# A change to a kernel

A Trainium2 kernel in Tile for eight cores. Each change is traced through the code before it is run; then its result is given, and at the end why.

## The inputs

From the reference program:

~~~python
kernel_name = 'mk_adaln_d1_jaxref_r4_f8030c'
_drawn_inputs = setup_float32
def setup_float32(seed: int=0):
    np.random.seed(seed)
    _w = jnp.asarray
    def _L0_attn_setup():
        import jax, jax.numpy as jnp
        import numpy as np
        BATCH, SEQ, D_MODEL, D_STATE = (4, 1024, 512, 256)
        key = jax.random.key(0)
        kx, kb, kc = jax.random.split(key, 3)
        x = jax.random.normal(kx, (BATCH, SEQ, D_MODEL), dtype=jnp.float32)
        B = jax.random.normal(kb, (D_STATE, D_MODEL), dtype=jnp.float32) * 0.01
        C = jax.random.normal(kc, (D_MODEL, D_STATE), dtype=jnp.float32) * 0.01
        D = jnp.zeros((D_MODEL,), dtype=jnp.float32)
        return {'x': x, 'B': B, 'C': C, 'D': D}
    _L0_attn_in = _L0_attn_setup()
    def _L0_ffn_setup():
        import jax, jax.numpy as jnp
        import numpy as np
        E = 8
        K = 2
        DIM = 512
        INTER = 352
        N_SHARED = 2
        STD = 0.02
        key = jax.random.key(0)
        ks = jax.random.split(key, 9)
        B, S = (2, 512)
        return {'x': jax.random.normal(ks[0], (B, S, DIM), dtype=jnp.float32), 'gate_w': jax.random.normal(ks[1], (E, DIM), dtype=jnp.float32) * STD, 'router_bias': jnp.zeros((E,), dtype=jnp.float32), 'W1': jax.random.normal(ks[2], (E, DIM, INTER), dtype=jnp.float32) * STD, 'W3': jax.random.normal(ks[3], (E, DIM, INTER), dtype=jnp.float32) * STD, 'W2': jax.random.normal(ks[4], (E, INTER, DIM), dtype=jnp.float32) * STD, 'sw1': jax.random.normal(ks[5], (N_SHARED * INTER, DIM), dtype=jnp.float32) * STD, 'sw3': jax.random.normal(ks[6], (N_SHARED * INTER, DIM), dtype=jnp.float32) * STD, 'sw2': jax.random.normal(ks[7], (DIM, N_SHARED * INTER), dtype=jnp.float32) * STD}
    _L0_ffn_in = _L0_ffn_setup()
    _L0_c = _w((lambda *s: np.random.randn(*s).astype(np.float32) * 0.05)(1, 512))
    _L0_wmod = _w((lambda *s: np.random.randn(*s).astype(np.float32) * 0.05)(512, 6 * 512) * 512 ** (-0.5))
    _d = {'L0_attn_x': _L0_attn_in['x'], 'L0_attn_B': _L0_attn_in['B'], 'L0_attn_C': _L0_attn_in['C'], 'L0_attn_D': _L0_attn_in['D'], 'L0_ffn_gate_w': _L0_ffn_in['gate_w'], 'L0_ffn_router_bias': _L0_ffn_in['router_bias'], 'L0_ffn_W1': _L0_ffn_in['W1'], 'L0_ffn_W3': _L0_ffn_in['W3'], 'L0_ffn_W2': _L0_ffn_in['W2'], 'L0_ffn_sw1': _L0_ffn_in['sw1'], 'L0_ffn_sw3': _L0_ffn_in['sw3'], 'L0_ffn_sw2': _L0_ffn_in['sw2'], 'L0_c': _L0_c, 'L0_wmod': _L0_wmod}
    _x0 = _d['L0_attn_x']
    _d['L0_attn_x'] = jax.random.normal(jax.random.fold_in(jax.random.key(0), 1), (1, 2048, 512), dtype=_x0.dtype)
    del _x0
    return _d
def setup_float32(seed=0):
    import zlib
    import numpy as np
    out = dict(_drawn_inputs(seed))
    spreads = {'L0_attn_D': (0.0, 0.325), 'L0_ffn_router_bias': (0.0, 0.8)}
    factors = {'L0_attn_B': 6.532,
     'L0_attn_C': 6.521,
     'L0_ffn_gate_w': 8.0,
     'L0_ffn_W1': 7.96,
     'L0_ffn_W3': 7.806,
     'L0_ffn_W2': 7.794,
     'L0_ffn_sw1': 3.999,
     'L0_ffn_sw3': 3.911,
     'L0_ffn_sw2': 3.904}
    for name, (base, spread) in spreads.items():
        noise = np.random.default_rng([zlib.crc32(name.encode()), seed]).standard_normal(out[name].shape)
        drawn = base * np.exp(spread * noise) if base else spread * noise
        out[name] = jnp.asarray(drawn.astype(out[name].dtype))
    for name, factor in factors.items():
        out[name] = (out[name] * factor).astype(out[name].dtype)
    return out
def setup_inputs():
    return {k: jnp.asarray(v).astype(jnp.bfloat16) for k, v in setup_float32(0).items()}
~~~

## The kernel

This version passes the check below.

~~~python
from concourse import mybir
import concourse.bass as bass
from concourse.libnrt import PhysicalAddress, get_dma_mask_from_physical, logical_to_physical_core_id
BF = mybir.dt.bfloat16
F32 = mybir.dt.float32
I32 = mybir.dt.int32
ACT = mybir.ActivationFunctionType
ALU = mybir.AluOpType
PE = mybir.EngineType.PE
ENGINES = {PE, mybir.EngineType.Activation, mybir.EngineType.DVE, mybir.EngineType.SP}
G8 = [list(range(8))]
T = 256
D = 512
E = 8
HID = 352
SH = 704
MO = (0, 128, 224)
def input_shard_spec():
    every = ("core_a", "core_b", "hbm")
    return {"L0_attn_x": (None, every, None), "L0_wmod": (None, every)}
def kernel(tc, ins, outs):
    nc = tc.nc
    v, s, g, pe = nc.vector, nc.scalar, nc.gpsimd, nc.tensor
    out = outs[0]
    with (
        tc.sbuf_pool(name="keep", bufs=1) as K,
        tc.sbuf_pool(name="work", bufs=3) as W,
        tc.psum_pool(name="ps", bufs=1) as PS,
        tc.manual_schedule(engines=ENGINES),
    ):
        banks = [PS.tile([128, 512], F32, name=f"bank{i}") for i in range(8)]
        def f2(i):
            return banks[i][:].rearrange("p (i f) -> p i f", i=2)
        def b4(i):
            return banks[i][:].bitcast(BF).rearrange("p (c f) -> p c f", c=4)
        c_sb = K.tile([128, 4], BF, name="c_sb")
        wm = K.tile([128, 4, 384], BF, name="wm")
        x_sb = K.tile([128, 2, D], BF, name="x_sb")
        b_sb = K.tile([128, 2, D], BF, name="b_sb")
        cc_sb = K.tile([128, 4, 256], BF, name="cc_sb")
        d_row = K.tile([4, 128], BF, name="d_row")
        gw_sb = K.tile([8, D], BF, name="gw_sb")
        rb_bc = K.tile([128, E], BF, name="rb_bc")
        sw1 = K.tile([128, 6, D], BF, name="sw1")
        sw3 = K.tile([128, 6, D], BF, name="sw3")
        sw2 = K.tile([128, 4, SH], BF, name="sw2")
        w1 = [K.tile([128, 4, HID], BF, name=f"w1_{e}") for e in range(E)]
        w3 = [K.tile([128, 4, HID], BF, name=f"w3_{e}") for e in range(E)]
        w2 = [K.tile([128, 3, D], BF, name=f"w2_{e}") for e in range(E)]
        ident = K.tile([128, 128], BF, name="ident")
        ones = K.tile([128, 128], BF, name="ones")
        upper = K.tile([128, 128], BF, name="upper")
        iota_r = K.tile([128, 256], BF, name="iota_r")
        iota_c = K.tile([128, 2], F32, name="iota_c")
        mhalf = K.tile([128, 2], F32, name="mhalf")
        warm = K.tile([128, 2], F32, name="warm")
        s.dma_start(out=c_sb[:], in_=ins["L0_c"][0].rearrange("(p k) -> p k", k=4))
        nc.sync.dma_start(out=wm[:], in_=ins["L0_wmod"][:, :].rearrange("(p k) n -> p k n", k=4))
        v.memset(warm[:], 0.0)
        s.activation(warm[:, 0:1], warm[:, 1:2], ACT.Sigmoid)
        nc.sync.dma_start(out=x_sb[:], in_=ins["L0_attn_x"][0].rearrange("(a p) d -> p a d", p=128))
        nc.sync.dma_start(out=b_sb[:], in_=ins["L0_attn_B"][:, :].rearrange("(a p) d -> p a d", p=128))
        nc.sync.dma_start(out=cc_sb[:], in_=ins["L0_attn_C"][:, :].rearrange("(a p) d -> p a d", p=128))
        s.dma_start(out=gw_sb[:], in_=ins["L0_ffn_gate_w"][:, :])
        s.dma_start(out=d_row[:], in_=ins["L0_attn_D"][:].rearrange("(c p) -> c p", p=128))
        s.dma_start(out=rb_bc[:], in_=ins["L0_ffn_router_bias"][:].unsqueeze(0).to_broadcast([128, E]))
        v.memset(ident[:], 0.0)
        g.affine_select(out=ident[:], in_=ident[:], compare_op=ALU.not_equal, fill=1.0, base=0, pattern=[[-1, 128]], channel_multiplier=1)
        v.memset(ones[:], 1.0)
        v.memset(mhalf[:], -0.5)
        g.affine_select(out=upper[:], in_=ones[:], compare_op=ALU.is_gt, fill=0.0, base=0, pattern=[[1, 128]], channel_multiplier=-1)
        g.iota(iota_r[:], pattern=[[1, 256]], base=1, channel_multiplier=0, allow_small_or_imprecise_dtypes=True)
        g.iota(iota_c[:], pattern=[[128, 2]], base=1, channel_multiplier=1, allow_small_or_imprecise_dtypes=True)
        v.memset(banks[0][:], 0.0)
        for e in range(E):
            v.memset(w2[e][0:32, 2, :], 0.0)
        def spin(n):
            for _ in range(n):
                pe.matmul(banks[7][:, 0:128], ones[:], ones[:], start=True, stop=True)
        sg = K.tile([128, 4], F32, name="sg")
        scf = K.tile([128, 4], F32, name="scf")
        sc = K.tile([128, 4, 2], BF, name="sc")
        s.activation(sg[:], c_sb[:], ACT.Sigmoid)
        v.tensor_tensor(scf[:], sg[:], c_sb[:], ALU.mult)
        v.tensor_copy(sc[:, :, 0], scf[:])
        v.tensor_tensor(sc[:, :, 1], scf[:], sc[:, :, 0], ALU.subtract)
        spin(24)
        mp = banks[0][:, 0:6].rearrange("p (q i) -> p q i", i=2)
        for q in range(3):
            for k in range(4):
                pe.matmul(mp[:, q, :], wm[:, k, q * 128:(q + 1) * 128], sc[:, k, :], start=(k == 0), stop=(k == 3))
        mine = K.tile([128, 3], F32, name="mine")
        mods = K.tile([128, 8, 3], F32, name="mods")
        v.tensor_reduce(mine[:], mp[:], mybir.AxisListType.X, ALU.add)
        with tc.collective(replica_groups=G8, shared_outs=[mods[:]], sems=1) as cc:
            (recv,) = cc.sems
            inc = cc.remote_dma_broadcast_einops(mods[:], mine[:], remote_sem=recv, repeat="R p f -> S p R f")
            cc.wait_inc(recv, inc, acquire=[mods[:]])
        st1 = K.tile([128, 2, 6], F32, name="st1")
        mv1 = K.tile([128, 2, 2], F32, name="mv1")
        rs1 = K.tile([128, 2], F32, name="rs1")
        nm1 = K.tile([128, 2], F32, name="nm1")
        xf = K.tile([128, 2, D], F32, name="xf")
        xhi = K.tile([128, 2, D], BF, name="xhi")
        xlo = K.tile([128, 2, D], BF, name="xlo")
        def rstd(js, mv, rs, nm):
            v.tensor_scalar(rs[:, js], mv[:, js, 1], 1e-5, None, ALU.add)
            g.tensor_tensor(rs[:, js], rs[:, js], mhalf[:, js], ALU.pow)
            v.scalar_tensor_tensor(nm[:, js], mv[:, js, 0], -1.0, rs[:, js], ALU.mult, ALU.mult)
        hold = v.bn_stats(st1[:, 0, :], x_sb[:, 0, :])
        v.bn_stats(st1[:, 1, :], x_sb[:, 1, :])
        for j in range(2):
            v.bn_aggr(mv1[:, j, :], st1[:, j, :])
        rstd(slice(0, 2), mv1, rs1, nm1)
        def after(dma, inst):
            tc.add_manual_dep(dma.ins, inst.ins.name, mybir.DependencyInfo(mybir.DependencyClass.Sync, mybir.DependencyReason.DATA), reason="the broadcast first")
        for t, n in ((sw1, "L0_ffn_sw1"), (sw3, "L0_ffn_sw3")):
            q = nc.sync.dma_start(out=t[:, 0:5, :], in_=ins[n][0:640, :].rearrange("(a p) d -> p a d", p=128))
            if t is sw1:
                after(q, hold)
            nc.sync.dma_start(out=t[0:64, 5, :], in_=ins[n][640:704, :])
        nc.sync.dma_start(out=sw2[:], in_=ins["L0_ffn_sw2"][:, :].rearrange("(a p) h -> p a h", p=128))
        for e in range(E):
            nc.sync.dma_start(out=w1[e][:], in_=ins["L0_ffn_W1"][e].rearrange("(c p) h -> p c h", p=128))
            nc.sync.dma_start(out=w3[e][:], in_=ins["L0_ffn_W3"][e].rearrange("(c p) h -> p c h", p=128))
        for e in range(E):
            nc.sync.dma_start(out=w2[e][:, 0:2, :], in_=ins["L0_ffn_W2"][e, 0:256, :].rearrange("(c p) d -> p c d", p=128))
            nc.sync.dma_start(out=w2[e][32:128, 2, :], in_=ins["L0_ffn_W2"][e, 256:352, :])
        def flip(i, src, js=(0, 1)):
            pt = b4(i)
            for j in js:
                for c in range(4):
                    pe.transpose(pt[:, c, j * 128:(j + 1) * 128], src[:, j, c * 128:(c + 1) * 128], ident[:])
            return pt
        bT = K.tile([128, 4, 256], BF, name="bT")
        spin(8)
        s.copy(bT[:], flip(1, b_sb))
        gwT = K.tile([128, 4, E], BF, name="gwT")
        d_f = K.tile([128, 4], F32, name="d_f")
        pt = banks[0][:, 16:64].bitcast(BF)
        for c in range(4):
            pe.transpose(pt[:, c * E:(c + 1) * E], gw_sb[:, c * 128:(c + 1) * 128], ident[0:8, 0:8])
        pe.transpose(pt[:, 32:36], d_row[:], ident[0:4, 0:4])
        v.tensor_copy(gwT[:], pt[:, 0:32].rearrange("p (c e) -> p c e", c=4))
        v.tensor_copy(d_f[:], pt[:, 32:36])
        cT = K.tile([128, 2, D], BF, name="cT")
        pt = banks[2][:].bitcast(BF).rearrange("p (n d) -> p n d", n=2)
        for n in range(2):
            for c in range(4):
                pe.transpose(pt[:, n, c * 128:(c + 1) * 128], cc_sb[:, c, n * 128:(n + 1) * 128], ident[:])
        for j in range(2):
            v.tensor_scalar(xhi[:, j, :], x_sb[:, j, :], mv1[:, j, 0:1], rs1[:, j:j + 1], ALU.subtract, ALU.mult)
            s.activation(xf[:, j, :], x_sb[:, j, :], ACT.Identity, bias=nm1[:, j:j + 1], scale=rs1[:, j:j + 1])
        v.tensor_copy(cT[:], pt)
        xhiT = K.tile([128, 4, T], BF, name="xhiT")
        xloT = K.tile([128, 4, T], BF, name="xloT")
        xcT = K.tile([128, 4, T], BF, name="xcT")
        v.tensor_copy(xhiT[:], flip(3, xhi))
        for j in range(2):
            v.tensor_tensor(xlo[:, j, :], xf[:, j, :], xhi[:, j, :], ALU.subtract)
        dD = K.tile([128, 4, 128], BF, name="dD")
        for c in range(4):
            v.tensor_scalar(dD[:, c, :], ident[:], d_f[:, c:c + 1], None, ALU.mult)
        parts = (xhiT, xcT, xloT)
        pr = f2(5)
        def pre(i):
            for n in range(2):
                for c in range(4):
                    pe.matmul(pr[:, n, :], bT[:, c, n * 128:(n + 1) * 128], parts[i][:, c, :], start=(i == 0 and c == 0 and n == 0), stop=(i == 2 and c == 3), skip_group_check=True)
        def skip(i):
            for j in range(2):
                for c in range(4):
                    pe.matmul(banks[6 + j][:, c * 128:(c + 1) * 128], parts[i][:, c, j * 128:(j + 1) * 128], dD[:, c, :], start=(i == 0 and c == 0), stop=False, skip_group_check=True)
        pre(0)
        m6 = mods[:].rearrange("p r f -> p (r f)").rearrange("p (j c) -> p j c", c=4)
        for c in range(4):
            if c < 3:
                v.tensor_scalar(xcT[:, c, :], xhiT[:, c, :], m6[:, 1, c:c + 1], m6[:, 0, c:c + 1], ALU.mult, ALU.add)
            else:
                s.activation(xcT[:, c, :], xhiT[:, c, :], ACT.Identity, bias=m6[:, 0, c:c + 1], scale=m6[:, 1, c:c + 1])
        s.copy(xloT[:], flip(4, xlo))
        skip(0)
        pre(1)
        pre(2)
        swT = [K.tile([128, 4, SH], BF, name=f"swT{i}") for i in range(2)]
        def turn13(i, c, bk, copy):
            pt = banks[bk][:].bitcast(BF)
            t = (sw1, sw3)[i]
            for a in range(6):
                hp = 128 if a < 5 else 64
                pe.transpose(pt[:, a * 128:a * 128 + hp], t[0:hp, a, c * 128:(c + 1) * 128], ident[0:hp, 0:hp])
            copy(swT[i][:, c, :], pt[:, 0:SH])
        sw2T = K.tile([128, 6, D], BF, name="sw2T")
        def turn2(a, bk, copy):
            pt = banks[bk][:].bitcast(BF).rearrange("p (i d) -> p i d", i=2)
            for i in range(2):
                hp = 128 if a + i < 5 else 64
                for c in range(4):
                    pe.transpose(pt[0:hp, i, c * 128:(c + 1) * 128], sw2[:, c, (a + i) * 128:(a + i) * 128 + hp], ident[:])
            if a < 4:
                copy(sw2T[:, a:a + 2, :], pt)
            else:
                copy(sw2T[:, 4, :], pt[:, 0, :])
                copy(sw2T[0:64, 5, :], pt[0:64, 1, :])
        skip(1)
        skip(2)
        sgn = K.tile([128, 2, 4], F32, name="sgn")
        gab = K.tile([128, 2, 4], F32, name="gab")
        gh = K.tile([128, 2, 2, 4], BF, name="gh")
        v.tensor_scalar(sgn[:], m6[:, 2::3, :], 0.0, 2.0, ALU.is_ge, ALU.mult)
        v.scalar_tensor_tensor(gab[:], m6[:, 2::3, :], -1.0, m6[:, 2::3, :], ALU.mult, ALU.max)
        v.tensor_scalar(gab[:], gab[:], 0.25, None, ALU.max)
        v.scalar_tensor_tensor(gab[:], sgn[:], -1.0, gab[:], ALU.add, ALU.mult)
        v.tensor_copy(gh[:, 0], gab[:])
        v.tensor_tensor(gh[:, 1], gab[:], gh[:, 0], ALU.subtract)
        g_bc = K.tile([128, 2, D], F32, name="g_bc")
        def spread(i, bk):
            for c in range(4):
                for h in range(2):
                    pe.matmul(banks[bk][:, c * 128:(c + 1) * 128], gh[:, h, i, c:c + 1].to_broadcast([128, 128]), ident[:], start=(h == 0), stop=(h == 1))
            s.copy(g_bc[:, i, :], banks[bk][:])
        stf = K.tile([128, 2, T], F32, name="stf")
        shi = K.tile([128, 2, T], BF, name="shi")
        slo = K.tile([128, 2, T], BF, name="slo")
        for n in range(2):
            s.activation(stf[:, n, :], pr[:, n, :], ACT.Tanh)
            v.tensor_copy(shi[:, n, :], stf[:, n, :])
            v.tensor_tensor(slo[:, n, :], stf[:, n, :], shi[:, n, :], ALU.subtract)
        spread(0, 1)
        turn13(0, 0, 2, s.copy)
        turn13(0, 1, 3, v.tensor_copy)
        one_c = K.tile([128, 4], F32, name="one_c")
        gmf = K.tile([128, 4, E], F32, name="gmf")
        gm = K.tile([128, 2, 4, E], BF, name="gm")
        sbp = K.tile([128, 2, 4], BF, name="sbp")
        x1 = K.tile([128, 2, D], F32, name="x1")
        st2 = K.tile([128, 2, 6], F32, name="st2")
        mv2 = K.tile([128, 2, 2], F32, name="mv2")
        rs2 = K.tile([128, 2], F32, name="rs2")
        nm2 = K.tile([128, 2], F32, name="nm2")
        for j in range(2):
            for n in range(2):
                for i, st in enumerate((shi, slo)):
                    pe.matmul(banks[6 + j][:], st[:, n, j * 128:(j + 1) * 128], cT[:, n, :], start=False, stop=(i == 1 and n == 1), skip_group_check=True)
        turn13(0, 2, 4, s.copy)
        turn13(0, 3, 5, s.copy)
        spread(1, 1)
        for c in range(4):
            turn13(1, c, 2 + c, s.copy if c < 3 else v.tensor_copy)
        for j in range(2):
            v.tensor_tensor(x1[:, j, :], banks[6 + j][:], g_bc[:, 0, :], ALU.mult)
            v.tensor_tensor(x1[:, j, :], x1[:, j, :], x_sb[:, j, :], ALU.add)
            v.bn_stats(st2[:, j, :], x1[:, j, :])
            v.bn_aggr(mv2[:, j, :], st2[:, j, :])
            rstd(slice(j, j + 1), mv2, rs2, nm2)
        v.tensor_scalar(one_c[:], m6[:, 4, :], 1.0, None, ALU.add)
        v.tensor_tensor(gmf[:], gwT[:], one_c[:].unsqueeze(2).to_broadcast([128, 4, E]), ALU.mult)
        v.tensor_copy(gm[:, 0], gmf[:])
        v.tensor_tensor(gm[:, 1], gmf[:], gm[:, 0], ALU.subtract)
        v.tensor_copy(sbp[:, 0, :], m6[:, 3, :])
        v.tensor_tensor(sbp[:, 1, :], m6[:, 3, :], sbp[:, 0, :], ALU.subtract)
        x2f, x2hi, x2lo, x2hiT, x2loT = xf, xhi, xlo, xhiT, xloT
        for j in range(2):
            s.activation(x2f[:, j, :], x1[:, j, :], ACT.Identity, bias=nm2[:, j:j + 1], scale=rs2[:, j:j + 1])
            v.tensor_scalar(x2hi[:, j, :], x1[:, j, :], mv2[:, j, 0:1], rs2[:, j:j + 1], ALU.subtract, ALU.mult)
        for j in range(2):
            v.tensor_tensor(x2lo[:, j, :], x2f[:, j, :], x2hi[:, j, :], ALU.subtract)
        turn2(0, 2, s.copy)
        turn2(2, 3, s.copy)
        turn2(4, 4, s.copy)
        h2T = K.tile([128, 4, T], BF, name="h2T")
        pt = flip(5, x2hi)
        for c in range(4):
            if c % 2 == 0:
                v.tensor_scalar(h2T[:, c, :], pt[:, c, :], one_c[:, c:c + 1], m6[:, 3, c:c + 1], ALU.mult, ALU.add)
            else:
                s.activation(h2T[:, c, :], pt[:, c, :], ACT.Identity, bias=m6[:, 3, c:c + 1], scale=one_c[:, c:c + 1])
        v.tensor_copy(x2hiT[:], pt)
        s.copy(x2loT[:], flip(6, x2lo))
        ss = K.tile([128, 6, T], BF, name="ss")
        sls = {}
        def up(a):
            hp = 128 if a < 5 else 64
            p = f2(1 + a)
            for i in range(2):
                for c in range(4):
                    pe.matmul(p[0:hp, i, :], swT[i][:, c, a * 128:a * 128 + hp], h2T[:, c, :], start=(c == 0), stop=(c == 3))
        def up_silu(a):
            hp = 128 if a < 5 else 64
            sls[a] = W.tile([128, T], BF, name="sl")
            s.activation(sls[a][0:hp, :], f2(1 + a)[0:hp, 0, :], ACT.Silu)
        def up_mul(a):
            hp = 128 if a < 5 else 64
            v.tensor_tensor(ss[0:hp, a, :], sls.pop(a)[0:hp, :], f2(1 + a)[0:hp, 1, :], ALU.mult)
        scores = K.tile([128, 2, E], F32, name="scores")
        lg = banks[0][:, 64:64 + 16].rearrange("p (j e) -> p j e", j=2)
        up(0)
        up(1)
        for j in range(2):
            tj = slice(j * 128, (j + 1) * 128)
            ops = []
            for c in range(4):
                ops += [(sbp[:, h, c:c + 1].to_broadcast([128, 128]), gwT[:, c, :]) for h in range(2)]
            for c in range(4):
                ops += [(x2hiT[:, c, tj], gm[:, 0, c, :]), (x2hiT[:, c, tj], gm[:, 1, c, :])]
            for c in range(4):
                ops += [(x2loT[:, c, tj], gm[:, 0, c, :])]
            for q, (l, r) in enumerate(ops):
                pe.matmul(lg[:, j, :], l, r, start=(q == 0), stop=(q == len(ops) - 1))
        s.activation(scores[:], lg, ACT.Sigmoid)
        s.activation(warm[:, 0:1], scores[:, 0, 0:1], ACT.Silu)
        sel = K.tile([128, 2, E], F32, name="sel")
        top = K.tile([128, 2, 8], F32, name="top")
        mask = K.tile([128, 2, E], F32, name="mask")
        maskb = K.tile([128, 2, E], BF, name="maskb")
        gates = K.tile([128, 2, E], F32, name="gates")
        gateb = K.tile([128, 2, E], BF, name="gateb")
        den = K.tile([128, 2], F32, name="den")
        posm = K.tile([128, 2, E], F32, name="posm")
        posb = K.tile([128, 2, E], BF, name="posb")
        v.tensor_tensor(sel[:], scores[:], rb_bc[:].unsqueeze(1).to_broadcast([128, 2, E]), ALU.add)
        for j in range(2):
            v.max(top[:, j, :], sel[:, j, :])
        for j in range(2):
            v.tensor_scalar(mask[:, j, :], sel[:, j, :], top[:, j, 1:2], None, ALU.is_ge)
        v.tensor_copy(maskb[:], mask[:])
        up(2)
        up(3)
        p = banks[0][:, 96:112].rearrange("p (j e) -> p j e", j=2)
        pc = banks[0][:, 128:136]
        for j in range(2):
            pe.matmul(pc, ones[:], maskb[:, j, :], start=(j == 0), stop=(j == 1))
        pe.matmul(p[:, 0, :], upper[:], maskb[:, 0, :], start=True, stop=True)
        pe.matmul(p[:, 1, :], ones[:], maskb[:, 0, :], start=True, stop=False)
        pe.matmul(p[:, 1, :], upper[:], maskb[:, 1, :], start=False, stop=True)
        up_silu(0)
        up_silu(1)
        up_mul(0)
        cnt = K.tile([1, 3, E], I32, name="cnt")
        cntf = K.tile([1, 2, E], F32, name="cntf")
        v.tensor_scalar(cnt[:, 0, :], pc[0:1, :], 1.0, None, ALU.max)
        v.scalar_tensor_tensor(posm[:], p, 1.0, mask[:], ALU.add, ALU.mult)
        for i, lim in enumerate((0.0, 128.0)):
            v.tensor_scalar(cntf[:, i, :], pc[0:1, :], lim, 255.0, ALU.is_gt, ALU.mult)
        v.tensor_scalar(cnt[:, 1:3, :], cntf[:], 1.0, None, ALU.add)
        PT = K.tile([128, 2, E, 256], BF, name="PT")
        def onehot(e):
            for j in range(2):
                v.tensor_scalar(PT[:, j, e, :], iota_r[:], posm[:, j, e:e + 1], None, ALU.is_equal)
        onehot(0)
        up_mul(1)
        for a in (2, 3):
            up_silu(a)
            up_mul(a)
        up(4)
        up(5)
        h2 = K.tile([128, 2, D], BF, name="h2")
        pt = banks[7][:].bitcast(BF).rearrange("p (j d) -> p j d", j=2)
        for j in range(2):
            for c in range(4):
                pe.transpose(pt[:, j, c * 128:(c + 1) * 128], h2T[:, c, j * 128:(j + 1) * 128], ident[:])
        s.copy(h2[:], pt)
        for a in (4, 5):
            up_silu(a)
        onehot(1)
        for a in (4, 5):
            up_mul(a)
        v.tensor_copy(posb[:], posm[:])
        v.tensor_tensor(gates[:], scores[:], mask[:], ALU.mult)
        v.tensor_reduce(den[:], gates[:], mybir.AxisListType.X, ALU.add)
        v.tensor_scalar(den[:], den[:], 1e-12, None, ALU.max)
        v.reciprocal(den[:], den[:])
        for j in range(2):
            v.tensor_scalar(gateb[:, j, :], gates[:, j, :], den[:, j:j + 1], None, ALU.mult)
        _, regs = nc.values_load_multi_w_load_instructions(
            cnt[:].rearrange("o a e -> o (a e)"), engines=(PE,), min_val=1, max_val=256,
            skip_runtime_bounds_check_because="clamped to 1..256 on the Vector engine: a count of 256 tokens, or 1 / 256")
        shp = []
        for i in range(3 * E):
            a = pe.shape_register(i)
            pe.move_shape([a], [[(1, regs[i])]])
            shp.append(a)
        n_sh, y_sh = shp[0:E], (shp[E:2 * E], shp[2 * E:])
        ring = {"l": list(range(7)), "n": 0}
        def nb():
            b = ring["l"][ring["n"] % len(ring["l"])]
            ring["n"] += 1
            return b
        accs = [7, None]
        def shared2(dh):
            for a in range(6):
                hp = 128 if a < 5 else 64
                for t in range(2):
                    pe.matmul(f2(accs[dh])[:, t, :], ss[0:hp, a, t * 128:(t + 1) * 128], sw2T[0:hp, a, dh * 256:dh * 256 + 256], start=(a == 0 and t == 0), stop=False, skip_group_check=True)
        posbc = x2f[:].rearrange("p j d -> p (j d)").bitcast(BF).rearrange("p (e t) -> p e t", e=E)
        S = K.tile([128, 2, E, T], BF, name="S")
        gslot = K.tile([128, E, 2], F32, name="gslot")
        def slots(e2):
            p = f2(nb())
            for i in range(2):
                for j in range(2):
                    pe.matmul(p[:, i, j * 128:(j + 1) * 128], posb[:, j, 2 * e2 + i:2 * e2 + i + 1].to_broadcast([128, 128]), ident[:], start=True, stop=True)
            es = slice(2 * e2, 2 * e2 + 2)
            s.copy(posbc[:, es, :], p)
            for j in range(2):
                v.tensor_scalar(S[:, j, es, :], posbc[:, es, :], iota_c[:, j:j + 1], None, ALU.is_equal)
        se = []
        for t in (sw1, sw3):
            flat = t[:].rearrange("p a d -> p (a d)")
            se += [flat[:, i * 768:(i + 1) * 768].rearrange("p (m n) -> p m n", m=3) for i in range(4)]
        hgs = {}
        def gather(e):
            hg = hgs[e] = W.tile([128, 4, 256], BF, name="hg")
            for c2 in range(2):
                p = f2(nb())
                for i in range(2):
                    c = 2 * c2 + i
                    for j in range(2):
                        pe.matmul(p[:, i, :].shape_from_register(n_sh[e]), h2[:, j, c * 128:(c + 1) * 128], PT[:, j, e, :].shape_from_register(n_sh[e]), start=(j == 0), stop=(j == 1))
                (v.tensor_copy if c2 else s.copy)(hg[:, 2 * c2:2 * c2 + 2, :], p)
        def expand(e):
            hg = hgs[e]
            for m in range(3):
                p = f2(nb())
                for i, w in enumerate((w1, w3)):
                    for c in range(4):
                        pe.matmul(p[:, i, :].shape_from_register(n_sh[e]), w[e][:, c, MO[m]:MO[m] + 128], hg[:, c, :].shape_from_register(n_sh[e]), start=(c == 0), stop=(c == 3))
                sl = W.tile([128, 256], BF, name="sl")
                s.activation(sl[:], p[:, 0, :], ACT.Silu)
                v.tensor_tensor(se[e][:, m, :], sl[:], p[:, 1, :], ALU.mult)
        gather(0)
        gather(1)
        shared2(0)
        onehot(2)
        for e in range(E):
            expand(e)
            if e + 2 < E:
                gather(e + 2)
            if e + 3 < E:
                onehot(e + 3)
            if 1 <= e < 5:
                slots(e - 1)
        pbk = nb()
        p = banks[pbk][:, 0:16].rearrange("p (e j) -> p e j", j=2)
        for e in range(E):
            for j in range(2):
                for i in range(2):
                    pe.matmul(p[:, e, j:j + 1], PT[:, i, e, j * 128:(j + 1) * 128], gateb[:, i, e:e + 1], start=(i == 0), stop=(i == 1))
        v.tensor_copy(gslot[:], p)
        accs[1] = nb()
        shared2(1)
        order = [nb() for _ in range(6)]
        ring["l"], ring["n"] = [b for b in order if b != accs[1]], 0
        ys = {}
        def contract(dh, e):
            ds = slice(dh * 256, dh * 256 + 256)
            y = ys[dh, e] = W.tile([128, 2, 256], BF, name="y", bufs=6)
            p = f2(nb())
            for j in range(2):
                for k in range(3):
                    pe.matmul(p[:, j, :].shape_from_register(y_sh[j][e]), se[e][:, k, j * 128:(j + 1) * 128], w2[e][:, k, ds].shape_from_register(y_sh[j][e]), start=(k == 0), stop=(k == 2))
            s.activation(y[:, 0, :], p[:, 0, :], ACT.Copy, scale=gslot[:, e, 0:1])
            v.tensor_scalar(y[:, 1, :], p[:, 1, :], gslot[:, e, 1:2], None, ALU.mult)
        def combine(dh, e):
            y = ys.pop((dh, e))
            for j in range(2):
                for t in range(2):
                    pe.matmul(f2(accs[dh])[:, t, :].shape_from_register(y_sh[j][e]), S[:, j, e, t * 128:(t + 1) * 128], y[:, j, :].shape_from_register(y_sh[j][e]), start=False, stop=(e == 7 and j == 1), skip_group_check=True)
        def send(dh):
            ds = slice(dh * 256, dh * 256 + 256)
            fin = K.tile([128, 2, 256], BF, name=f"fin{dh}")
            for t in range(2):
                tmp = W.tile([128, 256], F32, name="tmp")
                v.tensor_tensor(tmp[:], f2(accs[dh])[:, t, :], g_bc[:, 1, ds], ALU.mult)
                v.tensor_tensor(fin[:, t, :], tmp[:], x1[:, t, ds], ALU.add)
            rows = out[0, :, ds].rearrange("(r t p) d -> p (r t) d", r=8, p=128)
            got = every[dh]
            for arm in tc.SwitchCoreId([mybir.EngineType.Pool, mybir.EngineType.SP]):
                rank = arm.logical % 8
                phys = [logical_to_physical_core_id(arm.logical - rank + r, arm.node_id_4, trn_type="TRN2") for r in range(8)]
                lanes = [get_dma_mask_from_physical(p, phys[0]) for p in phys]
                if rank:
                    to = PhysicalAddress.from_phys(phys[0], node_id=arm.node_id_4)
                    cc.remote_dma(got[:, rank - 1].rearrange("p t f -> p (t f)"), fin[:].rearrange("p t f -> p (t f)"), remote_sem=cc.sems[dh], pid=to.pnc, routing_id=to.rid, dma_engine_mask=lanes[rank])
                else:
                    if dh == 0:
                        cc.wait_entry_barrier(synchronizes=[got[:]])
                    nc.sync.dma_start(out=rows[:, 0:2, :], in_=fin[:])
                    cc.wait_inc(cc.sems[dh], sum(m.bit_count() for m in lanes[1:]), acquire=[got[:]])
                    nc.sync.dma_start(out=rows[:, 2:16, :], in_=got[:].rearrange("p r t d -> p (r t) d"))
        every = [K.tile([128, 7, 2, 256], BF, name=f"every{dh}") for dh in range(2)]
        cc_cm = tc.collective(replica_groups=G8, shared_outs=[t[:] for t in every], sems=2)
        cc = cc_cm.__enter__()
        steps = [(dh, e) for dh in range(2) for e in range(E)]
        AHEAD = 4
        for st in steps[:AHEAD]:
            contract(*st)
        for i, st in enumerate(steps):
            if i + AHEAD < len(steps):
                contract(*steps[i + AHEAD])
            combine(*st)
            if st[1] == E - 1:
                send(st[0])
        cc_cm.__exit__(None, None, None)
~~~

## The check

Each version is built for the chip and then run in the instruction-level simulator with its race detector on. The run must end, and the outputs must be finite and agree with the reference within bounds. A version can fail by a data race, a semaphore race, a deadlock, NaN or inf, wrong values, a read of memory that it has not written, or a refusal by the build. The simulator fills memory that was never written with NaN and refuses most reads of bytes that still belong to an earlier tile. Tile gives a tile its slot at its first write; tiles of one tag take their slots in the order in which the code first writes them, while other ready work may be reordered; a deadlock over slots is found when the kernel is built. The race detector takes semaphore waits and drains, with what follows from them, as order. Queue order serves between TensorE's matmuls and transposes, except in the row-tile case below; on another engine it does not order a compute instruction's write after an earlier compute instruction's read, whatever the distance. It also counts as data races, when nothing orders them, two engines on one PSUM bank and 32-partition quadrant, reads included; two matmuls from different row tiles of one tiling mode into one bank and quadrant; and two Pool instructions in which different Q7 cores both read or both write the same 16 partitions, the cores being counted from each operand's start partition. A wait on an engine's compute instruction covers its earlier compute instructions. Most reads of SBUF or PSUM bytes last written under another tensor's name are refused, padding included.

## Change 1, to the kernel above

~~~diff
--- before.py
+++ after.py
@@ -103,15 +103,16 @@
         xf = K.tile([128, 2, D], F32, name="xf")
         xhi = K.tile([128, 2, D], BF, name="xhi")
         xlo = K.tile([128, 2, D], BF, name="xlo")
-        def rstd(js, mv, rs, nm):
+        def rstd(js, mv, rs):
             v.tensor_scalar(rs[:, js], mv[:, js, 1], 1e-5, None, ALU.add)
             g.tensor_tensor(rs[:, js], rs[:, js], mhalf[:, js], ALU.pow)
+        def shift(js, mv, rs, nm):
             v.scalar_tensor_tensor(nm[:, js], mv[:, js, 0], -1.0, rs[:, js], ALU.mult, ALU.mult)
         hold = v.bn_stats(st1[:, 0, :], x_sb[:, 0, :])
         v.bn_stats(st1[:, 1, :], x_sb[:, 1, :])
         for j in range(2):
             v.bn_aggr(mv1[:, j, :], st1[:, j, :])
-        rstd(slice(0, 2), mv1, rs1, nm1)
+        rstd(slice(0, 2), mv1, rs1)
         def after(dma, inst):
             tc.add_manual_dep(dma.ins, inst.ins.name, mybir.DependencyInfo(mybir.DependencyClass.Sync, mybir.DependencyReason.DATA), reason="the broadcast first")
         for t, n in ((sw1, "L0_ffn_sw1"), (sw3, "L0_ffn_sw3")):
@@ -143,24 +144,39 @@
         pe.transpose(pt[:, 32:36], d_row[:], ident[0:4, 0:4])
         v.tensor_copy(gwT[:], pt[:, 0:32].rearrange("p (c e) -> p c e", c=4))
         v.tensor_copy(d_f[:], pt[:, 32:36])
+        dD = K.tile([128, 4, 128], BF, name="dD")
+        for c in range(4):
+            v.tensor_scalar(dD[:, c, :], ident[:], d_f[:, c:c + 1], None, ALU.mult)
         cT = K.tile([128, 2, D], BF, name="cT")
         pt = banks[2][:].bitcast(BF).rearrange("p (n d) -> p n d", n=2)
         for n in range(2):
             for c in range(4):
                 pe.transpose(pt[:, n, c * 128:(c + 1) * 128], cc_sb[:, c, n * 128:(n + 1) * 128], ident[:])
-        for j in range(2):
-            v.tensor_scalar(xhi[:, j, :], x_sb[:, j, :], mv1[:, j, 0:1], rs1[:, j:j + 1], ALU.subtract, ALU.mult)
-            s.activation(xf[:, j, :], x_sb[:, j, :], ACT.Identity, bias=nm1[:, j:j + 1], scale=rs1[:, j:j + 1])
-        v.tensor_copy(cT[:], pt)
+        cTp = pt
+        shift(slice(0, 2), mv1, rs1, nm1)
         xhiT = K.tile([128, 4, T], BF, name="xhiT")
         xloT = K.tile([128, 4, T], BF, name="xloT")
         xcT = K.tile([128, 4, T], BF, name="xcT")
-        v.tensor_copy(xhiT[:], flip(3, xhi))
-        for j in range(2):
-            v.tensor_tensor(xlo[:, j, :], xf[:, j, :], xhi[:, j, :], ALU.subtract)
-        dD = K.tile([128, 4, 128], BF, name="dD")
-        for c in range(4):
-            v.tensor_scalar(dD[:, c, :], ident[:], d_f[:, c:c + 1], None, ALU.mult)
+        def flip2(dst, src, bks):
+            pts = []
+            for h, bk in enumerate(bks):
+                pt = b4(bk)
+                for j in range(2):
+                    for c in (2 * h, 2 * h + 1):
+                        pe.transpose(pt[:, c, j * 128:(j + 1) * 128], src[:, j, c * 128:(c + 1) * 128], ident[:])
+                pts.append(pt)
+            return pts
+        def evict2(dst, pts):
+            v.tensor_copy(dst[:, 0:2, :], pts[0][:, 0:2, :])
+            s.copy(dst[:, 2:4, :], pts[1][:, 2:4, :])
+        for j in range(2):
+            v.tensor_scalar(xhi[:, j, :], x_sb[:, j, :], mv1[:, j, 0:1], rs1[:, j:j + 1], ALU.subtract, ALU.mult)
+            s.activation(xf[:, j, :], x_sb[:, j, :], ACT.Identity, bias=nm1[:, j:j + 1], scale=rs1[:, j:j + 1])
+        spin(6)
+        evict2(xhiT, flip2(xhiT, xhi, (3, 4)))
+        g.tensor_tensor(xlo[:, 0, :], xf[:, 0, :], xhi[:, 0, :], ALU.subtract)
+        v.tensor_tensor(xlo[:, 1, :], xf[:, 1, :], xhi[:, 1, :], ALU.subtract)
+        s.copy(cT[:], cTp)
         parts = (xhiT, xcT, xloT)
         pr = f2(5)
         def pre(i):
@@ -178,8 +194,8 @@
                 v.tensor_scalar(xcT[:, c, :], xhiT[:, c, :], m6[:, 1, c:c + 1], m6[:, 0, c:c + 1], ALU.mult, ALU.add)
             else:
                 s.activation(xcT[:, c, :], xhiT[:, c, :], ACT.Identity, bias=m6[:, 0, c:c + 1], scale=m6[:, 1, c:c + 1])
-        s.copy(xloT[:], flip(4, xlo))
         skip(0)
+        evict2(xloT, flip2(xloT, xlo, (2, 3)))
         pre(1)
         pre(2)
         swT = [K.tile([128, 4, SH], BF, name=f"swT{i}") for i in range(2)]
@@ -228,74 +244,84 @@
             v.tensor_tensor(slo[:, n, :], stf[:, n, :], shi[:, n, :], ALU.subtract)
         spread(0, 1)
         turn13(0, 0, 2, s.copy)
-        turn13(0, 1, 3, v.tensor_copy)
         one_c = K.tile([128, 4], F32, name="one_c")
         gmf = K.tile([128, 4, E], F32, name="gmf")
         gm = K.tile([128, 2, 4, E], BF, name="gm")
         sbp = K.tile([128, 2, 4], BF, name="sbp")
-        x1 = K.tile([128, 2, D], F32, name="x1")
-        st2 = K.tile([128, 2, 6], F32, name="st2")
-        mv2 = K.tile([128, 2, 2], F32, name="mv2")
-        rs2 = K.tile([128, 2], F32, name="rs2")
-        nm2 = K.tile([128, 2], F32, name="nm2")
-        for j in range(2):
-            for n in range(2):
-                for i, st in enumerate((shi, slo)):
-                    pe.matmul(banks[6 + j][:], st[:, n, j * 128:(j + 1) * 128], cT[:, n, :], start=False, stop=(i == 1 and n == 1), skip_group_check=True)
-        turn13(0, 2, 4, s.copy)
-        turn13(0, 3, 5, s.copy)
-        spread(1, 1)
-        for c in range(4):
-            turn13(1, c, 2 + c, s.copy if c < 3 else v.tensor_copy)
-        for j in range(2):
-            v.tensor_tensor(x1[:, j, :], banks[6 + j][:], g_bc[:, 0, :], ALU.mult)
-            v.tensor_tensor(x1[:, j, :], x1[:, j, :], x_sb[:, j, :], ALU.add)
-            v.bn_stats(st2[:, j, :], x1[:, j, :])
-            v.bn_aggr(mv2[:, j, :], st2[:, j, :])
-            rstd(slice(j, j + 1), mv2, rs2, nm2)
         v.tensor_scalar(one_c[:], m6[:, 4, :], 1.0, None, ALU.add)
         v.tensor_tensor(gmf[:], gwT[:], one_c[:].unsqueeze(2).to_broadcast([128, 4, E]), ALU.mult)
         v.tensor_copy(gm[:, 0], gmf[:])
         v.tensor_tensor(gm[:, 1], gmf[:], gm[:, 0], ALU.subtract)
         v.tensor_copy(sbp[:, 0, :], m6[:, 3, :])
         v.tensor_tensor(sbp[:, 1, :], m6[:, 3, :], sbp[:, 0, :], ALU.subtract)
+        x1 = K.tile([128, 2, D], F32, name="x1")
+        st2 = K.tile([128, 2, 6], F32, name="st2")
+        mv2 = K.tile([128, 2, 2], F32, name="mv2")
+        rs2 = K.tile([128, 2], F32, name="rs2")
+        nm2 = K.tile([128, 2], F32, name="nm2")
+        for j in range(2):
+            for n in range(2):
+                for i, st in enumerate((shi, slo)):
+                    pe.matmul(banks[6 + j][:], st[:, n, j * 128:(j + 1) * 128], cT[:, n, :], start=False, stop=(i == 1 and n == 1), skip_group_check=True)
+        turn13(0, 1, 3, s.copy)
+        turn13(0, 2, 4, s.copy)
+        turn13(0, 3, 5, s.copy)
+        spread(1, 1)
         x2f, x2hi, x2lo, x2hiT, x2loT = xf, xhi, xlo, xhiT, xloT
-        for j in range(2):
+        def residual(j):
+            v.tensor_tensor(x1[:, j, :], banks[6 + j][:], g_bc[:, 0, :], ALU.mult)
+            v.tensor_tensor(x1[:, j, :], x1[:, j, :], x_sb[:, j, :], ALU.add)
+        def moments(j):
+            v.bn_stats(st2[:, j, :], x1[:, j, :])
+            v.bn_aggr(mv2[:, j, :], st2[:, j, :])
+            rstd(slice(j, j + 1), mv2, rs2)
+        def high(j):
+            shift(slice(j, j + 1), mv2, rs2, nm2)
+            v.tensor_scalar(x2hi[:, j, :], x1[:, j, :], mv2[:, j, 0:1], rs2[:, j:j + 1], ALU.subtract, ALU.mult)
             s.activation(x2f[:, j, :], x1[:, j, :], ACT.Identity, bias=nm2[:, j:j + 1], scale=rs2[:, j:j + 1])
-            v.tensor_scalar(x2hi[:, j, :], x1[:, j, :], mv2[:, j, 0:1], rs2[:, j:j + 1], ALU.subtract, ALU.mult)
-        for j in range(2):
-            v.tensor_tensor(x2lo[:, j, :], x2f[:, j, :], x2hi[:, j, :], ALU.subtract)
-        turn2(0, 2, s.copy)
-        turn2(2, 3, s.copy)
-        turn2(4, 4, s.copy)
+        residual(0)
+        moments(0)
+        residual(1)
+        turn13(1, 0, 2, s.copy)
+        turn13(1, 1, 3, s.copy)
+        high(0)
+        moments(1)
+        turn13(1, 2, 4, s.copy)
+        turn13(1, 3, 5, s.copy)
+        g.tensor_tensor(x2lo[:, 0, :], x2f[:, 0, :], x2hi[:, 0, :], ALU.subtract)
+        high(1)
+        v.tensor_tensor(x2lo[:, 1, :], x2f[:, 1, :], x2hi[:, 1, :], ALU.subtract)
+        turn2(0, 2, g.tensor_copy)
+        turn2(2, 3, g.tensor_copy)
+        turn2(4, 4, g.tensor_copy)
         h2T = K.tile([128, 4, T], BF, name="h2T")
-        pt = flip(5, x2hi)
+        pts = flip2(x2hiT, x2hi, (5, 6))
         for c in range(4):
-            if c % 2 == 0:
-                v.tensor_scalar(h2T[:, c, :], pt[:, c, :], one_c[:, c:c + 1], m6[:, 3, c:c + 1], ALU.mult, ALU.add)
+            if c < 2:
+                v.tensor_scalar(h2T[:, c, :], pts[0][:, c, :], one_c[:, c:c + 1], m6[:, 3, c:c + 1], ALU.mult, ALU.add)
             else:
-                s.activation(h2T[:, c, :], pt[:, c, :], ACT.Identity, bias=m6[:, 3, c:c + 1], scale=one_c[:, c:c + 1])
-        v.tensor_copy(x2hiT[:], pt)
-        s.copy(x2loT[:], flip(6, x2lo))
+                s.activation(h2T[:, c, :], pts[1][:, c, :], ACT.Identity, bias=m6[:, 3, c:c + 1], scale=one_c[:, c:c + 1])
+        evict2(x2hiT, pts)
+        evict2(x2loT, flip2(x2loT, x2lo, (7, 1)))
         ss = K.tile([128, 6, T], BF, name="ss")
         sls = {}
+        UP = (2, 3, 4, 5, 6, 1)
         def up(a):
             hp = 128 if a < 5 else 64
-            p = f2(1 + a)
+            p = f2(UP[a])
             for i in range(2):
                 for c in range(4):
                     pe.matmul(p[0:hp, i, :], swT[i][:, c, a * 128:a * 128 + hp], h2T[:, c, :], start=(c == 0), stop=(c == 3))
         def up_silu(a):
             hp = 128 if a < 5 else 64
             sls[a] = W.tile([128, T], BF, name="sl")
-            s.activation(sls[a][0:hp, :], f2(1 + a)[0:hp, 0, :], ACT.Silu)
+            s.activation(sls[a][0:hp, :], f2(UP[a])[0:hp, 0, :], ACT.Silu)
         def up_mul(a):
             hp = 128 if a < 5 else 64
-            v.tensor_tensor(ss[0:hp, a, :], sls.pop(a)[0:hp, :], f2(1 + a)[0:hp, 1, :], ALU.mult)
+            v.tensor_tensor(ss[0:hp, a, :], sls.pop(a)[0:hp, :], f2(UP[a])[0:hp, 1, :], ALU.mult)
         scores = K.tile([128, 2, E], F32, name="scores")
         lg = banks[0][:, 64:64 + 16].rearrange("p (j e) -> p j e", j=2)
         up(0)
-        up(1)
         for j in range(2):
             tj = slice(j * 128, (j + 1) * 128)
             ops = []
@@ -324,8 +350,8 @@
         for j in range(2):
             v.tensor_scalar(mask[:, j, :], sel[:, j, :], top[:, j, 1:2], None, ALU.is_ge)
         v.tensor_copy(maskb[:], mask[:])
+        up(1)
         up(2)
-        up(3)
         p = banks[0][:, 96:112].rearrange("p (j e) -> p j e", j=2)
         pc = banks[0][:, 128:136]
         for j in range(2):
@@ -336,7 +362,9 @@
         up_silu(0)
         up_silu(1)
         up_mul(0)
-        cnt = K.tile([1, 3, E], I32, name="cnt")
+        counts = K.tile([1, 3 * E + 1], I32, name="counts")
+        cnt = counts[:, 0:3 * E].rearrange("o (a e) -> o a e", e=E)
+        v.memset(counts[:, 3 * E:], 1)
         cntf = K.tile([1, 2, E], F32, name="cntf")
         v.tensor_scalar(cnt[:, 0, :], pc[0:1, :], 1.0, None, ALU.max)
         v.scalar_tensor_tensor(posm[:], p, 1.0, mask[:], ALU.add, ALU.mult)
@@ -352,6 +380,7 @@
         for a in (2, 3):
             up_silu(a)
             up_mul(a)
+        up(3)
         up(4)
         up(5)
         h2 = K.tile([128, 2, D], BF, name="h2")
@@ -373,14 +402,12 @@
         for j in range(2):
             v.tensor_scalar(gateb[:, j, :], gates[:, j, :], den[:, j:j + 1], None, ALU.mult)
         _, regs = nc.values_load_multi_w_load_instructions(
-            cnt[:].rearrange("o a e -> o (a e)"), engines=(PE,), min_val=1, max_val=256,
+            counts[:], engines=(PE,), min_val=1, max_val=256,
             skip_runtime_bounds_check_because="clamped to 1..256 on the Vector engine: a count of 256 tokens, or 1 / 256")
-        shp = []
-        for i in range(3 * E):
-            a = pe.shape_register(i)
-            pe.move_shape([a], [[(1, regs[i])]])
-            shp.append(a)
-        n_sh, y_sh = shp[0:E], (shp[E:2 * E], shp[2 * E:])
+        n_sh, y_sh = {}, ({}, {})
+        def extent(to, e, i):
+            to[e] = pe.shape_register(i * E + e)
+            pe.move_shape([to[e]], [[(regs[3 * E], regs[i * E + e])]])
         ring = {"l": list(range(7)), "n": 0}
         def nb():
             b = ring["l"][ring["n"] % len(ring["l"])]
@@ -403,13 +430,14 @@
             es = slice(2 * e2, 2 * e2 + 2)
             s.copy(posbc[:, es, :], p)
             for j in range(2):
-                v.tensor_scalar(S[:, j, es, :], posbc[:, es, :], iota_c[:, j:j + 1], None, ALU.is_equal)
+                g.tensor_scalar(S[:, j, es, :], posbc[:, es, :], iota_c[:, j:j + 1], None, ALU.is_equal)
         se = []
         for t in (sw1, sw3):
             flat = t[:].rearrange("p a d -> p (a d)")
             se += [flat[:, i * 768:(i + 1) * 768].rearrange("p (m n) -> p m n", m=3) for i in range(4)]
         hgs = {}
         def gather(e):
+            extent(n_sh, e, 0)
             hg = hgs[e] = W.tile([128, 4, 256], BF, name="hg")
             for c2 in range(2):
                 p = f2(nb())
@@ -420,6 +448,8 @@
                 (v.tensor_copy if c2 else s.copy)(hg[:, 2 * c2:2 * c2 + 2, :], p)
         def expand(e):
             hg = hgs[e]
+            for j in range(2):
+                extent(y_sh[j], e, 1 + j)
             for m in range(3):
                 p = f2(nb())
                 for i, w in enumerate((w1, w3)):
@@ -459,8 +489,11 @@
             for j in range(2):
                 for k in range(3):
                     pe.matmul(p[:, j, :].shape_from_register(y_sh[j][e]), se[e][:, k, j * 128:(j + 1) * 128], w2[e][:, k, ds].shape_from_register(y_sh[j][e]), start=(k == 0), stop=(k == 2))
-            s.activation(y[:, 0, :], p[:, 0, :], ACT.Copy, scale=gslot[:, e, 0:1])
-            v.tensor_scalar(y[:, 1, :], p[:, 1, :], gslot[:, e, 1:2], None, ALU.mult)
+            for j in range(2):
+                if e % 2:
+                    v.tensor_scalar(y[:, j, :], p[:, j, :], gslot[:, e, j:j + 1], None, ALU.mult)
+                else:
+                    s.activation(y[:, j, :], p[:, j, :], ACT.Copy, scale=gslot[:, e, j:j + 1])
         def combine(dh, e):
             y = ys.pop((dh, e))
             for j in range(2):
~~~

### Trace

1. The hunks, in the diff's order.
 - `rstd` loses its third line; the line moves into a new `shift`. Buffers rs1, nm1, mv1.
 - `dD` moves up to just after `d_f`; the copy of `cT` from bank 2 moves later and to ScalarE as `s.copy(cT[:], cTp)`.
 - `flip2` and `evict2` are new: one transposed tensor over two banks, (3, 4) for xhi. `spin(6)` writes bank 7. Row half 0 of xlo goes to `g.tensor_tensor`.
 - xloT goes through banks (2, 3), after `skip(0)`.
 - `turn13(0, 1, 3, ...)` moves and goes to ScalarE; the gate preparation moves up; `residual`, `moments` and `high` replace the x1 loop; x2lo half 0 goes to Pool.
 - `turn2(0, 2, ...)`, `turn2(2, 3, ...)` and `turn2(4, 4, ...)` take `g.tensor_copy`.
 - h2T, x2hiT use banks (5, 6); x2loT uses (7, 1); `UP` renumbers the banks of `up`.
 - `up(1)`, `up(2)` and `up(3)` move.
 - `counts` [1, 25] replaces `cnt`; its column 24 is memset to 1; 25 registers are loaded.
 - `extent` makes shape registers on demand, with `regs[3 * E]` as step.
 - `slots` compares on `g.tensor_scalar`; `contract` alternates engines by e.

2. `rstd` and `shift`. Does each nm get its bytes before it is read? `shift(slice(0, 2), mv1, rs1, nm1)` stands before `s.activation(xf[:, j, :], ... bias=nm1...)`, and in `high(j)` the shift precedes the x2f activation. Both sources, mv and rs, are written by the earlier `bn_aggr` and the `rstd` call. Closed.

3. `dD` moved up. It reads `ident` and `d_f`; `v.tensor_copy(d_f[:], pt[:, 32:36])` stands directly above. Written under its own name before use.

4. Bank 2 and cT. The transposes of cc_sb fill bank 2, and `s.copy(cT[:], cTp)` now comes after `evict2(xhiT, ...)`. Does another write reach bank 2 first? The xhi flips use 3 and 4. The next writer is `flip2(xloT, xlo, (2, 3))`, later in program order, so a tracked write-after-read stands between it and the copy. The first reader of cT is the y matmul into banks 6 and 7, later still. Closed.

5. `flip2` by hand. h=0, bank 3: j=0 c=0, c=1, then j=1 c=0, c=1. h=1, bank 4: c=2, 3. `evict2` reads `pts[0][:, 0:2, :]` and `pts[1][:, 2:4, :]`, which are the chunks written. ScalarE reads bank 4 and VectorE bank 3. The unwritten halves of each bank are not read.

6. `spin(6)` writes `banks[7][:, 0:128]` with start and stop. Does it destroy a skip sum? `skip(0)` starts later, with start=True on bank 7 at c=0, which clears the bits of the whole bank. Nothing is lost.

7. `g.tensor_tensor(xlo[:, 0, :], xf[:, 0, :], xhi[:, 0, :], ALU.subtract)`: all three operands are SBUF tiles of K, a legal place for Pool. xf is F32 and xhi BF, as in the VectorE form. The Pool instruction before it in program order, the pow, works on rs1; nothing of xlo is in common. Closed. x2lo half 0 is the same form, on x2f and x2hi.

8. Banks around turn13. `turn13(0, 1, 3, s.copy)` writes bank 3 after the xloT eviction of bank 3 by ScalarE. Banks 4 and 5: pr in bank 5 is read by the Tanh before `turn13(0, 3, 5, s.copy)`. `spread(1, 1)` reuses bank 1 after `spread(0, 1)` was copied out. Program order gives each its reader first.

9. `turn2` with the new copy argument. The body is
 `pt = banks[bk][:].bitcast(BF).rearrange("p (i d) -> p i d", i=2)`
 followed by transposes into pt, then `copy(sw2T[:, a:a + 2, :], pt)` for a below 4 and `copy(sw2T[:, 4, :], pt[:, 0, :])`, `copy(sw2T[0:64, 5, :], pt[0:64, 1, :])` for a = 4. `banks` comes from `PS.tile([128, 512], F32, ...)` with PS a `tc.psum_pool`.
 First call: `turn2(0, 2, g.tensor_copy)`, so `copy` is GpSimd's tensor_copy and its source is bank 2, in PSUM. Second call: a=2, bank 3. Third: a=4, bank 4, two copies. That makes four Pool instructions with a PSUM source.
 Is that legal? `g` is `nc.gpsimd`, a fixed engine, not the any-engine form that would be routed elsewhere, so the copy cannot move to another engine. The Trainium skill's page "PSUM — Partial Sum Buffer" states that GpSimd has no read or write port to PSUM and that a GpSimd op with a PSUM operand fails the back end's verifier. No other line moves the data out of PSUM first. The operand is therefore refused when the kernel is built, on every schedule.

10. The other Pool additions. In `slots`, `g.tensor_scalar(S[:, j, es, :], posbc[:, es, :], iota_c[:, j:j + 1], None, ALU.is_equal)` has posbc as a view of x2f (SBUF), S in SBUF and iota_c in SBUF. posbc is written by `s.copy` from the PSUM bank, which is ScalarE and legal. This one stays within Pool's memory.

11. h2T and `up`. h2T chunks 0 and 1 read bank 5 on VectorE, chunks 2 and 3 bank 6 on ScalarE; the x2hiT eviction follows the same split. x2loT takes bank 7 (x1 half 1 already read it in `residual(1)`) and bank 1 (g_bc already copied). UP = (2, 3, 4, 5, 6, 1): `up(0)` writes bank 2, which the turn2 copy must have read. For a = 5, bank 1, after x2loT's chunks 2 and 3 were read from it. Each a maps to a distinct bank, and `up_silu` and `up_mul` use the same table. The h2 transposes go to bank 7 after x2loT's bank 7 read. Consistent.

12. `counts`: 25 int32. Columns 0..7 come from `cnt[:, 0, :]`, 8..23 from `cnt[:, 1:3, :]`, 24 from the memset to 1. All 25 are written under the name counts before the load. For `extent(to, e, i)`, e=0 i=0 gives register 0; e=7 i=2 gives 23, with `regs[24]` = 1 as step. The fixed step was the literal 1; it is now a register that holds 1. The extents exist before use: `gather(e)` sets n_sh[e] first, and `expand(e)` sets both y_sh[j][e] before any `contract`. Whether `move_shape` takes a register as step is an open point.

13. `contract`: both halves of y are written, even e by ScalarE and odd e by VectorE, from p in PSUM to SBUF with a [P, 1] scale in gslot. Legal on both.

14. Weighing. The layout moves of steps 2 to 8, 11 and 13 close in the code. Step 9 is certain and comes first, since it is met at build, before any schedule is simulated: four `nc.gpsimd.tensor_copy` calls read PSUM banks 2, 3 and 4. The register step of step 12 is only an open point and would also be a matter for the build. The forecast is a refusal by the build.

Verdict before the run: the build refuses it (chance of passing: 2 in 100).

### Result

The version was refused by the build.

~~~text
ValueError: I-561 (InstTensorCopy): ins[0], tensor 'bank2_107', is in PSUM, which the Pool engine (nc.gpsimd) cannot read or write, and the compiler refuses it. Issue this instruction on nc.vector or nc.scalar, or give it a tensor in SBUF
~~~

## Trying a fix

Step 9 found it: `bank2_107` is the source of the `InstTensorCopy` that `turn2(0, 2, g.tensor_copy)` issues; the calls on banks 3 and 4 share the fault. VectorE takes all three. Separately, `up_silu(3)` and `up_mul(3)` precede `up(3)`, so `up(3)` moves before their loop.

~~~diff
--- before.py
+++ after.py
@@ -292,7 +292,7 @@
         high(1)
         v.tensor_tensor(x2lo[:, 1, :], x2f[:, 1, :], x2hi[:, 1, :], ALU.subtract)
-        turn2(0, 2, g.tensor_copy)
-        turn2(2, 3, g.tensor_copy)
-        turn2(4, 4, g.tensor_copy)
+        turn2(0, 2, v.tensor_copy)
+        turn2(2, 3, v.tensor_copy)
+        turn2(4, 4, v.tensor_copy)
         h2T = K.tile([128, 4, T], BF, name="h2T")
         pts = flip2(x2hiT, x2hi, (5, 6))
@@ -378,8 +378,8 @@
         onehot(0)
         up_mul(1)
+        up(3)
         for a in (2, 3):
             up_silu(a)
             up_mul(a)
-        up(3)
         up(4)
         up(5)
~~~

VectorE may read PSUM, so all four copies become legal, and their tracked order against the later `up` matmuls stays. With `up(3)` first, bank 5 holds its sums before `up_silu(3)` reads them, instead of leftovers from the x2hi transposes. The main remaining risk is `move_shape` with `regs[3 * E]` as step and a 25th loaded register, which the refused build may not have reached. A pass is likelier than not. Chance of passing: 80 in 100.

The patched version passed the check.

The pass confirms that the build accepts all four `turn2` copies on VectorE, and that `regs[3 * E]` as a step with 25 loaded registers builds. It does not show either hunk alone, so the move of `up(3)` rests on reading; nothing was run on a chip. The patch cures the fault. It gives up only Pool as the engine of these copies; `s.copy` would be another place to mend.

## Why change 1 failed

The rule that decides the case is on the operand's place: Pool can neither read nor write PSUM. The Trainium skill's page "PSUM — Partial Sum Buffer" states it, and no order of events changes it. Before the change the same `turn2` calls passed `s.copy`, and ScalarE may read PSUM.

The second fault follows another rule: a read takes what the code wrote before it. Tile orders a read after the writes that precede it in the code, so a matmul that fills the bank must stand before its first reader. In the kernel before the change `up(3)` stood before the loop over `(2, 3)`.

On a chip. The build refuses this version, so no program exists and nothing reaches a chip.

The trace in hindsight. The forecast was right, by the right cause: step 9 decided it. Step 11 is false where it closes `up` with "Consistent", and step 14 repeats that steps "11 and 13 close in the code". Change 1 puts `up(3)` after `for a in (2, 3)`, so `up_silu(3)` and `up_mul(3)` read bank `UP[3]` = 5 before `up(3)` writes it; the bank then holds the x2hi transposes and older bytes, and `ss[:, 3, :]` would be wrong (not run). The patched version moves `up(3)` before that loop. Step 1 is also wrong to list `up(2)` among the calls that move: its line is unchanged in the diff, and only its bank changes, from 3 to 4. Step 12's doubt about a register as step is settled: the patched version keeps that line and builds.

To carry over. When a change hands a different engine's copy function to a helper, check where the helper's source and destination live, since nc.gpsimd cannot touch PSUM. When producer calls such as `up(a)` are shifted among consumer loops, list each index's producer and first reader in code order.
